# A change to a kernel

A Trainium2 kernel in Tile. Each change is traced through the code before it is run; then its result is given, and at the end why.

## The kernel

This version passes the check below. Parts that the changes do not touch are left out, as marked.

~~~python
from contextlib import ExitStack
import concourse.bass as bass
import concourse.tile as tile
from concourse import mybir
from concourse._compat import with_exitstack
F32 = mybir.dt.float32
F32R = mybir.dt.float32r
BF16 = mybir.dt.bfloat16
I32 = mybir.dt.int32
AF = mybir.ActivationFunctionType
ALU = mybir.AluOpType
AX = mybir.AxisListType
PSUM = bass.MemoryType.PSUM
P = 128
LN_EPS = 1e-5
NORM_EPS = 1e-5
ROUND = 1.5 * 2.0**14
ROUND2 = 1.5 * 2.0**24
BIG = 2.0**120
F_MAX = 2.0**36
E_MAX = 2.0**98
NLV = 7
SF = 0
SE = NLV + 1
NSLOT = NLV + 2
def _tables():
    import numpy as np
    i = np.arange(P)[:, None]
    t = np.arange(P)[None, :]
    cum = np.zeros((P, 4, P), np.float32)
    cum[:, 0] = i <= t
    cum[:, 1] = -1.0 * (i > t)
    cum[:, 2] = 1.0
    cum[:, 3] = -1.0
    fi, gi = i % 64, t % 64
    pick = np.where(fi == gi, 1.0, 0.0) - np.where(fi < gi, 1.0, 0.0)
    pick = np.where(fi == 63, np.where(gi == 63, 0.0, -1.0), pick)
    pick = np.where(i // 64 == t // 64, pick, 0.0) * BIG
    tri = np.zeros((P, NSLOT, P), np.float32)
    am = np.zeros((P, NLV + 1, P), np.float32)
    tri[:, SF] = i > t
    tri[:, SE] = i <= t
    am[:, 0] = (i == t) & (t % 2 == 0)
    for lv in range(1, NLV + 1):
        n = 1 << lv
        h = n // 2
        late = t % n >= h
        ref = t // n * n + (h if lv == 1 else h - 1)
        tri[:, lv] = np.where(late, (i > ref) & (i <= t), (i > t) & (i <= ref))
        am[:, lv] = late & (i // n == t // n) & ((i % n < h) | ((lv == 1) & (i == t)))
    return {
        "cum": cum,
        "causal": (i <= t).astype(np.float32),
        "pick": pick.astype(np.float32),
        "ident": np.eye(P, dtype=np.float32),
        "tri": tri,
        "am": am,
    }
def _late(ap, lv):
    names = "abc"[: len(ap.shape) - 1]
    outer = " ".join(names)
    h = 1 if lv == 0 else 1 << (lv - 1)
    v = ap.rearrange(f"{outer} (n u h) -> {outer} n u h", u=2, h=h)
    idx = tuple([slice(None)] * (len(names) + 1) + [0 if lv == 0 else 1])
    return v[idx]
@with_exitstack
def macaron_kernel(
    ctx: ExitStack,
    tc: tile.TileContext,
    x: bass.AP,
    wq: bass.AP,
    wk: bass.AP,
    wv: bass.AP,
    wf: bass.AP,
    g_norm_w: bass.AP,
    wo: bass.AP,
    m1: bass.AP,
    m2: bass.AP,
    mb: bass.AP,
    w1: bass.AP,
    w2: bass.AP,
    b2: bass.AP,
    cum_d: bass.AP,
    causal_d: bass.AP,
    pick_d: bass.AP,
    ident_d: bass.AP,
    tri_d: bass.AP,
    am_d: bass.AP,
    out: bass.AP,
):
    nc = tc.nc
    NB, T, DM = x.shape
    H, DK = 4, 64
    NP = H // 2
    NCH = T // P
    KC = DM // P
    D1, D2 = mb.shape
    FF = D1 * D2
    NFC = FF // P
    DL = m1.shape[1]
    TU = 2 * P
    NU = T // TU
    G = 512 // D2
    def bc(ap, axis, n):
        a = ap.unsqueeze(axis)
        shape = list(a.shape)
        shape[axis] = n
        return a.to_broadcast(shape)
    cp = ctx.enter_context(tc.tile_pool(name="const", bufs=1))
    fast = ctx.enter_context(ExitStack())
    def pool(stack, name, bufs=1, psum=False):
        if psum:
            return stack.enter_context(tc.tile_pool(name=name, bufs=bufs, space=PSUM))
        return stack.enter_context(tc.tile_pool(name=name, bufs=bufs))
    fp, sp, kp = (pool(fast, n) for n in ("ffn", "seq", "chunk"))
    ps_m, ps_f, ps_a, ps_s = (
        pool(fast, n, k, True) for n, k in (("ps_m", 2), ("ps_f", 2), ("ps_a", 3), ("ps_s", 1))
    )
    xs = {}
    def load_x(b):
        t = sp.tile([P, NCH, DM], F32, tag="x", name=f"x_{b}", bufs=4)
        nc.sync.dma_start(out=t, in_=x[b].rearrange("(c p) d -> p c d", p=P))
        xs[b] = t
    def split(name, shape, src_load, tag, pool, bufs=1):
        st = pool.tile(shape, F32, tag=tag, name=f"st_{name}", bufs=bufs)
        src_load(st)
        hl = cp.tile([shape[0], 2] + shape[1:], F32R, tag=name, name=f"{name}_hl")
        nc.scalar.copy(hl[:, 0], st)
        nc.vector.tensor_sub(hl[:, 1], st, hl[:, 0])
        return hl
    ident = cp.tile([P, P], F32, tag="ident", name="ident")
    nc.sync.dma_start(out=ident, in_=ident_d)
    load_x(0)
    m1_hl = split(
        "m1", [P, KC, 2, DL],
        lambda st: [
            nc.sync.dma_start(out=st[:, :, u, :], in_=m1.rearrange("(kc p) l -> p kc l", p=P))
            for u in range(2)
        ], "xT", fp, 3,
    )
    m2_st = fp.tile([P, FF], F32, tag="hT", name="m2_st", bufs=2)
    for u in range(2):
        nc.sync.dma_start(out=m2_st[u * DL : (u + 1) * DL], in_=m2.rearrange("l a b -> l (a b)"))
    m2_a = cp.tile([P, FF], F32R, tag="m2a", name="m2_a")
    nc.scalar.copy(m2_a, m2_st)
    m2_b = cp.tile([DL + 2, FF], F32R, tag="m2b", name="m2_b")
    nc.vector.tensor_sub(m2_b[0:DL], m2_st[0:DL], m2_a[0:DL])
    mb_st = fp.tile([DL + 2, FF], F32, tag="hT", name="mb_st", bufs=2)
    mb_hi = fp.tile([DL + 2, FF], F32R, tag="eqT", name="mb_hi", bufs=3)
    for r in range(2):
        nc.sync.dma_start(
            out=mb_st[DL + r : DL + r + 1], in_=mb.rearrange("a b -> (a b)").unsqueeze(0)
        )
    rows = slice(DL, DL + 2)
    nc.scalar.copy(mb_hi[rows], mb_st[rows])
    sel = cp.tile([DL + 2, 1], F32, tag="sel", name="sel")
    nc.sync.dma_start(out=sel[rows], in_=ident_d[1:3, 2:3])
    nc.vector.scalar_tensor_tensor(
        m2_b[rows], mb_st[rows], sel[rows], mb_hi[rows], ALU.mult, ALU.subtract
    )
    sgn = cp.tile([DL + 2, 1], F32, tag="sgn", name="sgn")
    nc.vector.tensor_scalar(sgn[rows], sel[rows], 2.0, -1.0, ALU.mult, ALU.add)
    nc.vector.tensor_scalar(m2_b[rows], m2_b[rows], sgn[rows], None, ALU.mult)
    pick_f = kp.tile([P, P], F32, tag="aw", name="pick_f", bufs=5)
    nc.scalar.dma_start(out=pick_f, in_=pick_d)
    pick = cp.tile([P, P], BF16, tag="pick", name="pick")
    nc.vector.tensor_copy(pick, pick_f)
    w1_hl = split(
        "w1", [P, KC, FF],
        lambda st: nc.scalar.dma_start(out=st, in_=w1.rearrange("(kc p) a b -> p kc (a b)", p=P)),
        "hT", fp, 2,
    )
    w2_v = w2.rearrange("b (c u) m -> u b c m", u=2)
    w2_hl = split(
        "w2", [P, NFC, DM],
        lambda st: [
            nc.scalar.dma_start(out=st[u * D2 : (u + 1) * D2], in_=w2_v[u]) for u in range(2)
        ], "hT", fp, 2,
    )
    hb2 = cp.tile([P, DM], F32, tag="hb2", name="hb2")
    nc.scalar.dma_start(out=hb2, in_=b2.unsqueeze(0).to_broadcast([P, DM]))
    nc.vector.tensor_scalar_mul(hb2, hb2, 0.5)
    def proj(w):
        return lambda st: nc.sync.dma_start(out=st, in_=w.rearrange("(kc p) e -> p kc e", p=P))
    wq_hl = split("wq", [P, KC, DM], proj(wq), "qT", sp)
    wk_hl = split("wk", [P, KC, DM], proj(wk), "kT", sp)
    def load_vf(st):
        nc.sync.dma_start(out=st[:, :, 0:DM], in_=wv.rearrange("(kc p) e -> p kc e", p=P))
        nc.sync.dma_start(out=st[:, :, DM:], in_=wf.rearrange("(kc p) e -> p kc e", p=P))
    wvf_hl = split("wvf", [P, KC, 2 * DM], load_vf, "v", sp)
    gw = cp.tile([P, 1], F32, tag="gw", name="gw")
    for u in range(2):
        nc.sync.dma_start(out=gw[u * DK : (u + 1) * DK], in_=g_norm_w.unsqueeze(1))
    def load_wo(st):
        nc.sync.dma_start(out=st, in_=wo.rearrange("(kc p) e -> p kc e", p=P))
        nc.vector.tensor_scalar(st, st, gw, None, ALU.mult)
    wo_hl = split("wo", [P, KC, DM], load_wo, "ktok", sp)
    cum_st = sp.tile([P, 4, P], F32, tag="L", name="cum_st")
    nc.sync.dma_start(out=cum_st, in_=cum_d)
    cum = cp.tile([P, 4, P], F32R, tag="cum", name="cum")
    nc.scalar.copy(cum, cum_st)
    causal = cp.tile([P, P], F32, tag="causal", name="causal")
    nc.sync.dma_start(out=causal, in_=causal_d)
    one = cp.tile([P, 1], F32, tag="one", name="one")
    nc.gpsimd.memset(one, 1.0)
    eighth = cp.tile([P, 2], F32, tag="eighth", name="eighth")
    nc.gpsimd.memset(eighth[:, 0:1], 0.125)
    nc.gpsimd.memset(eighth[:, 1:2], -0.125)
    nc.scalar.preload_act_table_set("natural_log_exp_and_others")
    run = cp.tile([P, 8], F32, tag="run", name="run")
    nc.gpsimd.memset(run, 0.0)
    eqs, lr2s = [], []
    for n in range(2):
        t = cp.tile([P, D1, D2], BF16, tag=f"eq{n}", name=f"eq{n}")
        nc.gpsimd.memset(t.rearrange("p g d -> p (g d)"), 1.0)
        eqs.append(t)
        t = cp.tile([DL + 2, TU], F32R, tag=f"lr2{n}", name=f"lr2{n}")
        nc.gpsimd.memset(t.bitcast(F32), 1.0)
        lr2s.append(t)
    st = ps_s.tile([P, 2, NP, 2, DK], F32, tag="st", name="st")
    nc.vector.memset(st.rearrange("p i a u m -> p (i a u m)"), 0.0)
    def inv_sqrt(pool, var, n, scale, eps, name):
        v = pool.tile([P, n], F32, tag="rs_v", name=f"rsv_{name}", bufs=2)
        nc.vector.tensor_scalar(v, var, scale, eps, ALU.mult, ALU.add)
        return newton(pool, v, n, name)
    def newton(pool, v, n, name):
        y = pool.tile([P, n], F32, tag="rs_y", name=f"rsy_{name}", bufs=2)
        a = pool.tile([P, n], F32, tag="rs_a", name=f"rsa_{name}", bufs=2)
        nc.scalar.activation(y, v, AF.Ln)
        nc.scalar.activation(y, y, AF.Exp, scale=-0.5)
        nc.vector.tensor_mul(a, y, y)
        nc.vector.scalar_tensor_tensor(a, a, -0.5, v, ALU.mult, ALU.mult)
        nc.vector.scalar_tensor_tensor(y, a, 1.5, y, ALU.add, ALU.mult)
        return y
    def norm(xt, pool, name):
        st = pool.tile([P, NCH, 6], F32, tag="ln_st", name=f"st_{name}", bufs=2)
        mv = pool.tile([P, NCH, 2], F32, tag="ln_mv", name=f"mv_{name}", bufs=2)
        for c in range(NCH):
            nc.vector.bn_stats(st[:, c, :], xt[:, c, :])
            nc.vector.bn_aggr(mv[:, c, :], st[:, c, :])
        return mv, inv_sqrt(pool, mv[:, :, 1], NCH, 1.0, LN_EPS, name)
    def norm_transposed(xt, mv, rstd, c0, hi, lo, psum, tag, name):
        pt = psum.tile([P, KC, 2, P], F32, tag=tag, name=f"pxT_{name}")
        for n in range(2):
            c = c0 + n
            xn = kp.tile([P, DM], F32, tag="xn", name=f"xn_{name}_{c}", bufs=2)
# ... lines 247 to 251 left out
        ptv = pt.rearrange("p k n t -> p k (n t)")
        nc.scalar.copy(hi, ptv)
        nc.vector.tensor_sub(lo, ptv, hi)
    def mm3(o, ws, xs_, first=True, last=True, **kw):
        n = len(ws)
        for i in range(n):
            (wh, wl), (xh, xl) = ws[i], xs_[i]
            for j, (a, b_) in enumerate(((wh, xh), (wh, xl), (wl, xh))):
                nc.tensor.matmul(
                    o, a, b_, start=(first and i == 0 and j == 0),
                    stop=(last and i == n - 1 and j == 2), **kw,
                )
    n_eq, n_lr = [0], [0]
    def ffn_a(unit):
        xt, name, u, lnorm = unit["x"], unit["name"], unit["u"], unit["norm"]
        if u == 0:
            lnorm.append(norm(xt, fp, name))
            yield 0
        mv, rstd = lnorm[0]
        c0 = u * 2
        nm = f"{name}_{u}"
        xT = fp.tile([P, 2, KC, TU], F32R, tag="xT", name=f"xT_{nm}", bufs=3)
        unit["xT"] = xT
        norm_transposed(xt, mv, rstd, c0, xT[:, 0], xT[:, 1], ps_m, "ps", nm)
        nc.gpsimd.tensor_add(xt[:, c0 : c0 + 2, :], xt[:, c0 : c0 + 2, :], bc(hb2, 1, 2))
        yield 440
        pl = ps_m.tile([P, TU], F32, tag="ps", name=f"pl_{nm}")
# ... lines 279 to 283 left out
        lr = fp.tile([P, TU], F32R, tag="lr", name=f"lr_{nm}", bufs=2)
# ... lines 285 to 290 left out
        eqT = fp.tile([P, NFC, TU], BF16, tag="eqT", name=f"eqT_{nm}", bufs=3)
        unit["eqT"] = eqT
        for n in range(2):
            eq = eqs[n_eq[0] % 2]
            n_eq[0] += 1
            for hf in range(FF // 512):
                pm = ps_m.tile([P, G, D2], F32, tag="ps", name=f"pm_{nm}_{n}_{hf}")
                pmf = pm.rearrange("p g d -> p (g d)")
                cols = slice(hf * 512, (hf + 1) * 512)
                tok = slice(n * P, (n + 1) * P)
                nc.tensor.matmul(pmf, lr[:, tok], m2_a[:, cols], start=True, stop=False)
                nc.tensor.matmul(pmf, lr2[:, tok], m2_b[:, cols], start=False, stop=True)
                mx = fp.tile([P, G], F32, tag="mx", name=f"mx_{nm}_{n}_{hf}", bufs=2)
                nc.vector.tensor_reduce(mx, pm, AX.X, ALU.max)
                nc.vector.tensor_tensor(
                    eq[:, hf * G : (hf + 1) * G, 0 : D2 - 1], pm[:, :, 0 : D2 - 1],
                    bc(mx, 2, D2 - 1), ALU.is_equal,
                )
                yield 432
            nc.sync.dma_start_transpose(
                out=eqT[:, :, n * P : (n + 1) * P], in_=eq.rearrange("p g d -> p (g d)")
            )
    def ffn_w1(unit):
        xT, eqT = unit["xT"], unit["eqT"]
        nm = f"{unit['name']}_{unit['u']}"
        hT = fp.tile([P, 2, NFC, TU], F32R, tag="hT", name=f"hT_{nm}", bufs=2)
        unit["hT"] = hT
        for f2 in range(0, NFC, 2):
            pd = ps_f.tile([P, 2, TU], F32, tag="ps", name=f"pd_{nm}_{f2}")
            for i in range(2):
                fc = f2 + i
                fcols = slice(fc * P, (fc + 1) * P)
                nc.tensor.matmul(pd[:, i, :], pick, eqT[:, fc, :], start=True, stop=False)
                mm3(
                    pd[:, i, :],
                    [(w1_hl[:, 0, kc, fcols], w1_hl[:, 1, kc, fcols]) for kc in range(KC)],
                    [(xT[:, 0, kc], xT[:, 1, kc]) for kc in range(KC)], first=False,
                )
            hi, lo = hT[:, 0, f2 : f2 + 2, :], hT[:, 1, f2 : f2 + 2, :]
            nc.scalar.activation(hi, pd, AF.Relu)
            nc.vector.scalar_tensor_tensor(lo, pd, 0.0, hi, ALU.max, ALU.subtract)
            yield 1530
    def ffn_w2(unit):
        xt, hT, c0 = unit["x"], unit["hT"], unit["u"] * 2
        nm = f"{unit['name']}_{unit['u']}"
        po = ps_f.tile([P, 2, DM], F32, tag="ps", name=f"po_{nm}")
# ... lines 337 to 343 left out
        nc.vector.scalar_tensor_tensor(
            xt[:, c0 : c0 + 2, :], po, 0.5, xt[:, c0 : c0 + 2, :], ALU.mult, ALU.add
        )
        if unit["last"]:
            b = unit["b"]
            nc.sync.dma_start(
                out=out[b].rearrange("(c p) d -> p c d", p=P)[:, c0 : c0 + 2, :],
                in_=xt[:, c0 : c0 + 2, :],
            )
    def project_out(xt, o, rs, name):
        o_v = o.rearrange("p c (h e) -> p (c h) e", e=DK)
        oT = sp.tile([P, 2, KC, T], F32R, tag="X", name=f"oT_{name}")
        for u in range(NU):
            hs = slice(u * 2 * H, (u + 1) * 2 * H)
            nc.vector.tensor_tensor(o_v[:, hs], o_v[:, hs], bc(rs[:, hs], 2, DK), ALU.mult)
            pt = ps_a.tile([P, KC, 2, P], F32, tag="ps", name=f"poT_{name}_{u}")
# ... lines 360 to 369 left out
        for u in range(NU):
            py = ps_a.tile([P, 2, DM], F32, tag="ps", name=f"py_{name}_{u}")
# ... lines 372 to 381 left out
    def attention(b):
# ... lines 383 to 385 left out
        X = sp.tile([P, 2, KC, T], F32R, tag="X", name=f"X_{b}")
# ... lines 387 to 392 left out
        kT = sp.tile([P, NP, T], F32, tag="kT", name=f"kT_{b}")
        qT = sp.tile([P, NP, T], F32, tag="qT", name=f"qT_{b}")
        v = sp.tile([P, NCH, DM], F32, tag="v", name=f"v_{b}")
        L = sp.tile([P, NCH, DM], F32, tag="L", name=f"L_{b}")
        sums = sp.tile([P, 8], F32, tag="sums", name=f"sums_{b}", bufs=2)
        n_sum = NCH
        def project(w_hl, is_q, pr):
            cols = slice(pr * P, (pr + 1) * P)
            pp = ps_a.tile([P, T], F32, tag="ps", name=f"pqk_{b}_{pr}_{is_q}")
# ... lines 402 to 405 left out
            sg = sp.tile([P, T], F32, tag="sg", name=f"sg_{b}_{pr}_{is_q}", bufs=1)
# ... lines 407 to 409 left out
            if is_q:
                nc.vector.scalar_tensor_tensor(
                    qT[:, pr, :], pp, DK**-0.5, sg, ALU.mult, ALU.mult
                )
            else:
                nc.vector.tensor_mul(kT[:, pr, :], pp, sg)
        for c in range(NCH):
            pvf = ps_a.tile([P, 2 * DM], F32, tag="ps", name=f"pvf_{b}_{c}")
# ... lines 418 to 422 left out
            nc.scalar.activation(
                L[:, c, :], pvf[:, DM:], AF.Exp, scale=-1.0, accum_out=sums[:, c : c + 1]
            )
            nc.scalar.copy(v[:, c, :], pvf[:, 0:DM])
            yield 1300
        for pr in range(NP):
            project(wk_hl, False, pr)
            yield 1300
        for pr in range(NP):
# ... lines 432 to 434 left out
        Lhl = sp.tile([P, 2, NCH, DM], F32R, tag="X", name=f"Lhl_{b}")
# ... lines 436 to 443 left out
        ktok = sp.tile([P, NCH, DM], F32, tag="ktok", name=f"ktok_{b}")
        for c2 in range(0, NCH, 2):
            pk = ps_a.tile([P, 2, DM], F32, tag="ps", name=f"pk_{b}_{c2}")
# ... lines 447 to 454 left out
        ep = sp.tile([P, NCH, DM], F32, tag="ep", name=f"ep_{b}")
        sd = sp.tile([P, NCH, DM], F32, tag="sd", name=f"sd_{b}")
# ... lines 457 to 459 left out
        ):
            pc = ps_a.tile([P, 2, DM], F32, tag="ps", name=f"pc_{b}_{len(terms[0])}")
# ... lines 462 to 469 left out
            hl = sp.tile([P, 2, 2, DM], F32, tag="t1", name=f"hl_{b}_{len(terms[0])}")
# ... lines 471 to 473 left out
            for d, sign in ((e, -0.125), (g, 0.125)):
                t = sp.tile([P, 2, DM], F32, tag="sg", name=f"el_{b}_{len(terms[0])}_{sign}")
# ... lines 476 to 485 left out
        o = sp.tile([P, NCH, DM], F32, tag="t1", name=f"o_{b}")
        lsum = sp.tile([P, NCH, H], F32, tag="lsum", name=f"lsum_{b}", bufs=2)
        sts = [None]
        for c in range(NCH - 1):
# ... lines 490 to 498 left out
            t = kp.tile([P, 2, NP, P], F32, tag="sts", name=f"sts_{b}_{c}", bufs=2)
# ... lines 500 to 502 left out
        def block(c):
# ... lines 504 to 520 left out
            def token_pairs(k_, q_, name):
                res = []
                for u in range(2):
                    r = slice(u * DK, (u + 1) * DK)
                    pp = ps_a.tile([P, NP, P], F32, tag="ps", name=f"p{name}_{nm}_{u}")
# ... lines 526 to 529 left out
                    m = kp.tile([P, NP, P], F32, tag="aw", name=f"{name}_{nm}_{u}", bufs=5)
# ... lines 531 to 534 left out
            psd = ps_a.tile([P, NP, P], F32, tag="ps", name=f"psd_{nm}")
            for pr in range(NP):
                nc.tensor.transpose(psd[:, pr, :], sd[:, c, pr * P : (pr + 1) * P], ident)
            sdT = kp.tile([P, NP, P], F32, tag="sdT", name=f"sdT_{nm}", bufs=2)
            nc.scalar.copy(sdT, psd)
            yield 1090
            px = ps_a.tile([P, DM], F32, tag="ps", name=f"px_{nm}")
            by_pairs(px, a, sd, qT[:, :, tok], 0)
            p = kp.tile([P, H, DK], F32, tag="p", name=f"p_{nm}", bufs=2)
            pf = p.rearrange("p h m -> p (h m)")
            nc.vector.tensor_mul(pf, px, ep[:, c, :])
            nmx = kp.tile([P, H], F32, tag="nmx", name=f"nmx_{nm}", bufs=2)
# ... lines 547 to 554 left out
            ppT = ps_a.tile([P, NP, P], F32, tag="ps", name=f"ppT_{nm}")
            for pr in range(NP):
                nc.tensor.transpose(ppT[:, pr, :], pf[:, pr * P : (pr + 1) * P], ident)
            pT = kp.tile([P, NP, P], F32, tag="pT", name=f"pT_{nm}", bufs=2)
# ... lines 559 to 562 left out
            po = ps_a.tile([P, DM], F32, tag="ps", name=f"poa_{nm}")
# ... lines 564 to 566 left out
        live = [block(c) for c in range(NCH)]
        order = [live[0]]
# ... lines 569 to 579 left out
        sq = sp.tile([P, NCH, DM], F32, tag="ep", name=f"sq_{b}")
        nc.gpsimd.tensor_mul(sq, o, o)
        ss = sp.tile([P, NCH * H], F32, tag="ss", name=f"ss_{b}", bufs=2)
# ... lines 583 to 586 left out
        l2 = sp.tile([P, NCH * H], F32, tag="l2", name=f"l2_{b}", bufs=2)
# ... lines 588 to 592 left out
    def attention_any(xt):
        mv, rstd = norm(xt, sp, "any")
        X = sp.tile([P, 2, KC, T], F32R, tag="X", name="X")
        for u in range(NU):
            tok = slice(u * TU, (u + 1) * TU)
            norm_transposed(
                xt, mv, rstd, 2 * u, X[:, 0, :, tok], X[:, 1, :, tok], ps_a, "ps", f"any{u}"
            )
        kT = sp.tile([P, NP, T], F32, tag="kT", name="kT")
        for pr in range(NP):
            cols = slice(pr * P, (pr + 1) * P)
            for w_hl in (wq_hl, wk_hl):
                pp = ps_a.tile([P, 512], F32, tag="ps", name="pqk")
# ... lines 606 to 609 left out
                sg = sp.tile([P, T], F32, tag="sg", name="sg")
                nc.scalar.activation(sg, pp, AF.Exp, scale=-1.0)
                nc.vector.tensor_scalar_add(sg, sg, 1.0)
                nc.vector.reciprocal(sg, sg)
                if w_hl is wk_hl:
                    nc.vector.tensor_mul(kT[:, pr, :], pp, sg)
                    continue
                for u in range(2):
                    r = slice(u * DK, (u + 1) * DK)
# ... lines 619 to 623 left out
        v = sp.tile([P, NCH, DM], F32, tag="v", name="v")
        g8 = sp.tile([P, NCH, DM], F32, tag="g8", name="g8")
        s = sp.tile([P, NCH, DM], F32, tag="s", name="s")
        for c in range(NCH):
            pvf = ps_a.tile([P, 512], F32, tag="ps", name="pvf")
# ... lines 629 to 639 left out
        nc.scalar.activation(s, g8, AF.Exp, scale=0.125)
        nc.vector.tensor_scalar(s, s, -1.0, 1.0, ALU.mult, ALU.add)
        sT = sp.tile([P, NP, T], F32, tag="sT", name=f"sT", bufs=1)
        k = sp.tile([P, NCH, DM], F32, tag="k", name=f"k", bufs=1)
        for pr in range(NP):
            pt = ps_a.tile([P, 512], F32, tag="ps", name=f"psT_{pr}")
# ... lines 646 to 650 left out
        for c2 in range(0, NCH - 1, 2):
            pk = ps_a.tile([P, 2, DM], F32, tag="ps", name=f"pk_{c2}")
# ... lines 653 to 659 left out
        o = sp.tile([P, NCH, DM], F32, tag="o", name=f"o", bufs=1)
        hk = hv = None
        for c in range(NCH):
            tok = slice(c * P, (c + 1) * P)
            first_c, last_c = c == 0, c == NCH - 1
            nm = c
            d = kp.tile([P, NSLOT * DM + P], F32, tag="d", name=f"d_{nm}", bufs=1)
            for s0 in range(0, NSLOT, 2):
                pd = ps_a.tile([P, 512], F32, tag="ps", name=f"pdl_{nm}_{s0}")
                n = min(2, NSLOT - s0)
                for i in range(n):
                    nc.tensor.matmul(
                        pd[:, i * DM : (i + 1) * DM], tri[:, s0 + i, :], g8[:, c, :],
                        start=True, stop=True,
                    )
                w = n * DM
                if n == 1:
                    for h in range(H):
                        u, pr = h % 2, h // 2
                        nc.tensor.matmul(
                            pd[u * DK : (u + 1) * DK, w + pr * DK : w + (pr + 1) * DK],
                            ones, g8[:, c, h * DK : (h + 1) * DK], start=True, stop=True,
                        )
                    w += P
# ... lines 684 to 688 left out
            dT = kp.tile([P, NP, NLV + 1, P], F32, tag="dT", name=f"dT_{nm}", bufs=1)
            for pr in range(NP):
                for hf in range(2):
                    pd = ps_a.tile([P, 512], F32, tag="ps", name=f"pdT_{nm}_{pr}_{hf}")
                    nc.tensor.matmul(
                        pd, g8[:, c, pr * P : (pr + 1) * P],
                        tri[:, 1 + 4 * hf : 5 + 4 * hf, :].rearrange("p s t -> p (s t)"),
                        start=True, stop=True,
                    )
                    nc.scalar.activation(
# ... lines 699 to 701 left out
            sd = kp.tile([P, NLV + 1, DM], F32, tag="sd", name=f"sd_{nm}", bufs=1)
            nc.gpsimd.tensor_mul(sd, dd[:, 0 : NLV + 1, :], bc(s[:, c, :], 1, NLV + 1))
            sdT = kp.tile([P, NP, NLV, P], F32, tag="sdT", name=f"sdT_{nm}", bufs=1)
            nc.gpsimd.tensor_mul(sdT, dT[:, :, 0:NLV, :], bc(sT[:, :, tok], 2, NLV))
            pa = ps_a.tile([P, H, P], F32, tag="ps", name=f"pa_{nm}")
            for pr in range(NP):
                nc.tensor.matmul(
                    pa[:, 2 * pr : 2 * pr + 2, :], kT[:, pr, tok], q_bd[:, pr, c, :, :],
                    start=True, stop=True,
                )
            for l0 in range(0, NLV + 1, 2):
                a = kp.tile([P, 2, H, P], F32, tag="a", name=f"a_{nm}_{l0}", bufs=2)
# ... lines 714 to 716 left out
                px = ps_a.tile([P, 2, DM], F32, tag="ps", name=f"px_{nm}_{l0}")
                for h in range(H):
                    hc = slice(h * DK, (h + 1) * DK)
                    if l0 == 0:
                        nc.tensor.matmul(
                            px[:, 0, hc], a[:, 0, h, :], s[:, c, hc], start=True, stop=False
                        )
                        nc.tensor.matmul(
                            px[:, 0, hc], a[:, 1, h, :], sd[:, 1, hc], start=False, stop=True
                        )
                        if not first_c:
                            nc.tensor.matmul(
                                px[:, 1, hc], q_bd[:, h // 2, c, h % 2, :], hk[:, h // 2, :],
                                start=True, stop=True,
                            )
                    else:
                        for i in range(2):
                            nc.tensor.matmul(
                                px[:, i, hc], a[:, i, h, :], sd[:, l0 + i, hc],
                                start=True, stop=True,
                            )
                if l0 == 0:
                    nc.scalar.copy(dd[:, 1, :], px[:, 0, :])
                    if not first_c:
                        nc.vector.tensor_mul(dd[:, SE, :], dd[:, SE, :], px[:, 1, :])
                else:
                    nc.vector.tensor_mul(dd[:, l0 : l0 + 2, :], dd[:, l0 : l0 + 2, :], px)
            n = 3 if first_c else 4
            nc.gpsimd.tensor_add(dd[:, 1 : 1 + n, :], dd[:, 1 : 1 + n, :], dd[:, 5 : 5 + n, :])
            nc.gpsimd.tensor_add(dd[:, 1:3, :], dd[:, 1:3, :], dd[:, 3:5, :])
            p = kp.tile([P, H, DK], F32, tag="p", name=f"p_{nm}", bufs=2)
            pf = p.rearrange("p h m -> p (h m)")
            nc.gpsimd.tensor_add(pf, dd[:, 1, :], dd[:, 2, :])
            mx = kp.tile([P, H], F32, tag="amx", name=f"amx_{nm}", bufs=2)
            nc.vector.tensor_reduce(mx, p, AX.X, ALU.max)
            nc.vector.tensor_tensor(p, p, bc(mx, 2, DK), ALU.subtract)
            nc.scalar.activation(pf, pf, AF.Exp)
            sm = kp.tile([P, H], F32, tag="asm", name=f"asm_{nm}", bufs=2)
            nc.vector.tensor_reduce(sm, p, AX.X, ALU.add)
            nc.vector.reciprocal(sm, sm)
            nc.vector.tensor_tensor(p, p, bc(sm, 2, DK), ALU.mult)
            ppT = ps_a.tile([P, NP, P], F32, tag="ps", name=f"ppT_{nm}")
            for pr in range(NP):
                nc.tensor.transpose(ppT[:, pr, :], pf[:, pr * P : (pr + 1) * P], ident)
            pT = kp.tile([P, NP, P], F32, tag="pT", name=f"pT_{nm}", bufs=1)
            nc.scalar.copy(pT, ppT)
            end = kp.tile([P, NP], F32, tag="end", name=f"end_{nm}", bufs=2)
            nc.vector.tensor_copy(end, dT[:, :, NLV, P - 1])
            nc.vector.tensor_mul(dT[:, :, 1:, :], dT[:, :, 1:, :], bc(pT, 2, NLV))
            pat = p_at[c % 2]
            for l0 in range(0, NLV + 1, 4):
                pw = ps_r.tile([P, H, 4, P // 2], F32, tag="pw", name=f"pw_{nm}_{l0}")
                for lv in range(l0, l0 + 4):
                    h_lv = 1 if lv == 0 else 1 << (lv - 1)
                    for pr in range(NP):
                        for u in range(2):
                            r = slice(u * DK, (u + 1) * DK)
                            lhsT = sT[r, pr, tok] if lv == 0 else sdT[r, pr, lv - 1, :]
                            rhs = dT[r, pr, lv - 1, :] if lv > 1 else pT[r, pr, :]
                            nc.tensor.matmul(
                                pw[:, 2 * u + pr, lv - l0, :].rearrange(
                                    "p (n h) -> p n h", h=h_lv
                                ),
                                lhsT, _late(rhs, lv), start=True, stop=True,
                            )
                    nc.vector.copy_predicated(
# ... lines 783 to 786 left out
            po = ps_a.tile([P, DM], F32, tag="ps", name=f"poa_{nm}")
            for pr in range(NP):
                if not first_c:
                    nc.tensor.matmul(
                        po[:, pr * P : (pr + 1) * P], dT[:, pr, NLV, :], hv[:, pr, :],
                        start=True, stop=False,
                    )
                for u in range(2):
                    hc = slice((2 * pr + u) * DK, (2 * pr + u + 1) * DK)
                    nc.tensor.matmul(
                        po[:, hc], pat[:, 2 * u + pr, :], v[:, c, hc],
                        start=first_c, stop=(first_c or u == 1),
                    )
            nc.scalar.copy(o[:, c, :], po)
            if not last_c:
                pu = ps_a.tile([P, 4, DK], F32, tag="ps", name=f"pu_{nm}")
                for h in range(H):
                    hc = slice(h * DK, (h + 1) * DK)
                    r = slice((h % 2) * DK, (h % 2 + 1) * DK)
                    nc.tensor.matmul(
                        pu[r, h // 2, :], k[:, c, hc], sd[:, SF, hc], start=True, stop=True
                    )
                    nc.tensor.matmul(
                        pu[r, 2 + h // 2, :], sd[:, SF, hc], v[:, c, hc], start=True, stop=True
                    )
                hk_n = kp.tile([P, NP, DK], F32, tag="hk", name=f"hk_{nm}", bufs=2)
                hv_n = hv_bd[c % len(hv_bd)]
                if first_c:
                    nc.vector.tensor_copy(hk_n, pu[:, 0:2, :])
                else:
                    nc.vector.tensor_mul(hk_n, hk, d_end.rearrange("p (a m) -> p a m", a=NP))
                    nc.vector.tensor_add(hk_n, hk_n, pu[:, 0:2, :])
                for u in range(2):
                    r = slice(u * DK, (u + 1) * DK)
                    if first_c:
                        nc.vector.tensor_copy(hv_n[r, :, r], pu[r, 2:4, :])
                        continue
                    for pr in range(NP):
                        nc.vector.scalar_tensor_tensor(
                            hv_n[r, pr, r], hv[r, pr, r], end[r, pr : pr + 1],
                            pu[r, 2 + pr, :], ALU.mult, ALU.add,
                        )
                hk, hv = hk_n, hv_n
        ss = sp.tile([P, NCH * H], F32, tag="ss", name="ss")
        sq = sp.tile([P, NCH, DM], F32, tag="s", name="sq")
        nc.gpsimd.tensor_mul(sq, o, o)
        nc.vector.tensor_reduce(
            ss, sq.rearrange("p c (h e) -> p (c h) e", e=DK), AX.X, ALU.add
        )
        for _ in project_out(xt, o, inv_sqrt(sp, ss, NCH * H, 1.0 / DK, NORM_EPS, "o"), "any"):
            pass
    def units(name, b, last):
        lnorm = []
        return [
            {"x": xs[b], "b": b, "name": f"{name}{b}", "u": u, "norm": lnorm, "last": last}
            for u in range(NU)
        ]
    def chain(*gens):
        for g in gens:
            yield from g
    def merge(*streams):
        live = [[0.0, total, g] for total, g in streams if total]
        while live:
            s_ = min(live, key=lambda z: z[0] / z[1])
            r_ = next(s_[2], None)
            if r_ is None:
                live.remove(s_)
            else:
                s_[0] += r_ + 1.0
    A_COST = 440 + 650 + 4 * 432
    B_COST = 4 * 1530 + 2 * 2620
    ATT_COST = 36000
    pend = []
    def ffn_b(unit):
        g1 = ffn_w1(unit)
        g2 = ffn_w2(pend.pop(0)) if pend else iter(())
        for i in range(4):
            yield next(g1)
            if i % 2 == 1:
                r_ = next(g2, None)
                if r_ is not None:
                    yield r_
        for r_ in chain(g1, g2):
            yield r_
        pend.append(unit)
    def flush_b():
        while pend:
            yield from ffn_w2(pend.pop(0))
    def run_a(us):
        for u in us:
            yield from ffn_a(u)
    def run_b(us, flush):
        for u in us:
            yield from ffn_b(u)
        if flush:
            yield from flush_b()
    def ffn_stream(parts):
        for ub, ua in parts:
            live = []
            if ub:
                live.append([0.0, B_COST * len(ub), run_b(ub, False)])
            if ua:
                live.append([0.0, A_COST * len(ua), run_a(ua)])
            while live:
                s_ = min(live, key=lambda z: z[0] / z[1])
                r_ = next(s_[2], None)
                if r_ is None:
                    live.remove(s_)
                else:
                    s_[0] += r_ + 1.0
                    yield r_
    if NB > 1:
        load_x(1)
    fu = {0: units("f", 0, False)}
    for _ in run_a(fu[0]):
        pass
    if NB > 1:
        fu[1] = units("f", 1, False)
    for _ in ffn_stream([(fu[0], fu.get(1))]):
        pass
    for _ in flush_b():
        pass
    for b in range(NB):
        parts = []
        n = 0
        gu = units("g", b - 1, True) if b > 0 else None
        if b + 2 < NB:
            load_x(b + 2)
            fu[b + 2] = units("f", b + 2, False)
        parts.append((fu.get(b + 1), gu))
        parts.append((gu, fu.get(b + 2)))
        cost = sum(B_COST * len(u or ()) + A_COST * len(a or ()) for u, a in parts)
        merge((ATT_COST, attention(b)), (cost, ffn_stream(parts)))
        if pend and not pend[0]["last"]:
            for _ in flush_b():
                pass
    for _ in flush_b():
        pass
    gu = units("g", NB - 1, True)
    for _ in run_a(gu):
        pass
    for _ in run_b(gu, True):
        pass
    over = sp.tile([P, 8], F32, tag="sums", name="over", bufs=2)
    nc.vector.tensor_scalar(over[:, 0:NCH], run[:, 0:NCH], F_MAX, None, ALU.is_gt)
    nc.vector.tensor_scalar(over[:, NCH:], run[:, NCH:], E_MAX, None, ALU.is_gt)
    any_ = cp.tile([P, 1], F32, tag="any", name="any_")
    nc.vector.tensor_reduce(any_, over, AX.X, ALU.add)
    pn = ps_a.tile([1, 1], F32, tag="ps", name="pn")
    nc.tensor.matmul(pn, any_, one, start=True, stop=True)
    again = cp.tile([1, 1], I32, tag="again", name="again")
    nc.vector.tensor_copy(again, pn)
    fast.close()
    redo = nc.values_load(
        again[0:1, 0:1], min_val=0, max_val=8 * P
    )
    with tc.If(redo > 0), ExitStack() as slow:
        rp = pool(slow, "redo")
        tri = rp.tile([P, NSLOT, P], F32, tag="tri", name="tri")
        nc.sync.dma_start(out=tri, in_=tri_d)
        am = rp.tile([P, NLV + 1, P], F32, tag="am", name="am")
        nc.sync.dma_start(out=am, in_=am_d)
        ones = rp.tile([P, DK], F32, tag="ones", name="ones")
        nc.gpsimd.memset(ones, 1.0)
        q_bd = rp.tile([P, NP, NCH, 2, P], F32, tag="qbd", name="q_bd")
        nc.gpsimd.memset(q_bd.rearrange("p a c u t -> p (a c u t)"), 0.0)
        p_at, hv_bd = [], []
        for n in range(2):
            t = rp.tile([P, H, P], F32, tag=f"pat{n}", name=f"p_at{n}")
            nc.gpsimd.memset(t.rearrange("p h t -> p (h t)"), 0.0)
            p_at.append(t)
        for n in range(3):
            t = rp.tile([P, NP, P], F32, tag=f"hvbd{n}", name=f"hv_bd{n}")
            nc.gpsimd.memset(t.rearrange("p h t -> p (h t)"), 0.0)
            hv_bd.append(t)
        with tc.For_i(0, NB) as b:
            xt = rp.tile([P, NCH, DM], F32, tag="x", name="x_any")
            def rows_of(ap):
                return ap[bass.ds(b, 1)].rearrange("o (c p) d -> p (o c) d", p=P)
            nc.sync.dma_start(out=xt, in_=rows_of(x))
            def ffn_any(name):
                nonlocal fp, kp, ps_m, ps_f
                lnorm = []
                with ExitStack() as stack:
                    fp, kp = pool(stack, f"{name}_f"), pool(stack, f"{name}_k")
                    ps_m, ps_f = (pool(stack, f"{name}_{i}", 2, True) for i in "mf")
                    for u in range(NU):
                        unit = {"x": xt, "name": name, "u": u, "norm": lnorm, "last": False}
                        for g in (ffn_a(unit), ffn_w1(unit), ffn_w2(unit)):
                            for _ in g:
                                pass
            ffn_any("any_f")
            with ExitStack() as stack:
                sp, kp = pool(stack, "any_s"), pool(stack, "any_c")
                ps_a, ps_r = pool(stack, "any_a", 3, True), pool(stack, "any_r", 1, True)
                attention_any(xt)
            ffn_any("any_g")
            nc.sync.dma_start(out=rows_of(out), in_=xt)
_INS = [
    "L0_attn_x", "L0_attn_Wq", "L0_attn_Wk", "L0_attn_Wv", "L0_attn_Wf", "L0_attn_g_norm_w",
    "L0_attn_Wo", "L0_ffn_m1", "L0_ffn_m2", "L0_ffn_mb", "L0_ffn_w1", "L0_ffn_w2", "L0_ffn_b2",
]
def kernel(**inputs):
    import numpy as np
    import concourse.bacc as bacc
    from concourse.bass_utils import run_bass_kernel_spmd
    nc = bacc.Bacc("TRN2", target_bir_lowering=False, num_devices=1)
    arrays, args = {}, []
    named = [(name, inputs[name]) for name in _INS] + list(_tables().items())
    for name, a in named:
        a = np.ascontiguousarray(a)
        arrays[f"in_{name}_dram"] = a
        dt = mybir.dt.from_np(a.dtype)
        args.append(nc.dram_tensor(f"in_{name}_dram", a.shape, dt, kind="ExternalInput").ap())
    shape = arrays["in_L0_attn_x_dram"].shape
    args.append(nc.dram_tensor("out_0_dram", shape, F32, kind="ExternalOutput").ap())
    with tile.TileContext(nc) as tc:
        macaron_kernel(tc, *args)
    r = run_bass_kernel_spmd(nc, [arrays], core_ids=[0])
    return r.results[0]["out_0_dram"]
~~~

## The check

Each version is built for the chip and then run in the instruction-level simulator with its race detector on. The run must end, and the outputs must be finite and agree with the reference within bounds. A version can fail by a data race, a semaphore race, a deadlock, NaN or inf, wrong values, a read of memory that it has not written, or a refusal by the build. The simulator fills memory that was never written with NaN and refuses most reads of bytes that still belong to an earlier tile. Tile gives a tile its slot at its first write; tiles of one tag take their slots in the order in which the code first writes them, while other ready work may be reordered; a deadlock over slots is found when the kernel is built.

## Change 1, to the kernel above

~~~diff
--- before.py
+++ after.py
@@ -63,6 +63,162 @@
     v = ap.rearrange(f"{outer} (n u h) -> {outer} n u h", u=2, h=h)
     idx = tuple([slice(None)] * (len(names) + 1) + [0 if lv == 0 else 1])
     return v[idx]
+class _Engine:
+    def __init__(self, plan, name, real):
+        self.plan, self.name, self.real = plan, name, real
+    def __getattr__(self, method):
+        def record(*args, **kw):
+            self.plan.record(self.name, method, getattr(self.real, method), args, kw)
+        return record
+class Plan:
+    LATENCY = 70.0
+    DMA_LATENCY = 2000.0
+    def __init__(self, nc):
+        self.ops = []
+        self.preds = []
+        self.rank = []
+        self.touched = {}
+        self.users = {}
+        self.slots = {}
+        self.at = None
+        for name in ("tensor", "vector", "scalar", "gpsimd", "sync"):
+            setattr(self, name, _Engine(self, name, getattr(nc, name)))
+    @staticmethod
+    def free_range(ap):
+        dims = list(ap.ap)
+        row = dims[0][0]
+        first = ap.offset % row if row else ap.offset
+        return first, first + sum(abs(s) * (n - 1) for s, n in dims[1:])
+    @staticmethod
+    def width(ap):
+        n = 1
+        for k in list(ap.shape)[1:]:
+            n *= k
+        return n
+    def cost(self, engine, method, out, ins, kw, accum):
+        if engine == "sync":
+            return 60.0
+        if method in ("memset", "preload_act_table_set"):
+            return 200.0
+        n = max(self.width(a) for a in [out, *ins] if a is not None)
+        in_psum = any(a.space == PSUM for a in [out, *ins])
+        ptrs = sum(self.width(a) == 1 for a in ins) + accum
+        if engine == "tensor":
+            k = self.width(out)
+            if method == "transpose":
+                return 110.0
+            if out.dtype == F32 and ins[0].dtype == F32:
+                if list(out.shape)[0] > 64:
+                    return max(212.0, k * 4 / 2.4 + 5)
+                return k * 4 / 4.8 + 25
+            return max(100.0 if ins[0].dtype == F32R else 56.0, k / 2.4 + 2.5)
+        if engine == "vector":
+            if method in ("tensor_copy", "tensor_scalar", "tensor_scalar_mul") and not in_psum:
+                return n / 1.92 + 50 + 50 * ptrs
+            return n / 0.96 + 68
+        if engine == "scalar":
+            return n / 1.2 + (51 if in_psum else 93) + 93 * ptrs
+        if method == "tensor_scalar":
+            return n * 0.85 + 100
+        return n * 2.1 + 90
+    def record(self, engine, method, call, args, kw):
+        i = len(self.ops)
+        is_ap = lambda a: isinstance(a, bass.AP)
+        aps = [a for a in args if is_ap(a)] + [a for k, a in kw.items() if k != "out" and is_ap(a)]
+        outs, ins = [], []
+        if "out" in kw:
+            outs.append(kw["out"])
+            ins = aps
+        elif aps:
+            outs.append(aps[0])
+            ins = aps[1:]
+        accum = kw.get("accum_out")
+        if accum is not None:
+            outs.append(accum)
+            ins = [a for a in ins if a is not accum]
+        preds = set()
+        for ap, writes in [(a, False) for a in ins] + [(a, True) for a in outs]:
+            if ap.space not in (PSUM, bass.MemoryType.SB):
+                continue
+            t = ap.tensor.name
+            lo, hi = (0, 1 << 30) if ap.space == PSUM else self.free_range(ap)
+            if t not in self.touched:
+                self.touched[t] = []
+                self.users[t] = set()
+                meta = ap.tensor
+                fifo = self.slots.setdefault(meta.tag, [])
+                n = meta.tag_meta.bufs
+                if len(fifo) >= n:
+                    preds |= self.users[fifo[len(fifo) - n]]
+                fifo.append(t)
+            kept = []
+            for lo2, hi2, w2, j in self.touched[t]:
+                if (writes or w2) and lo <= hi2 and lo2 <= hi:
+                    preds.add(j)
+                    if writes and lo <= lo2 and hi2 <= hi:
+                        continue
+                kept.append((lo2, hi2, w2, j))
+            kept.append((lo, hi, writes, i))
+            self.touched[t] = kept
+            self.users[t].add(i)
+        preds.discard(i)
+        dur = self.cost(engine, method, outs[0] if outs else None, ins, kw, accum is not None)
+        self.ops.append((engine, call, args, kw, dur))
+        self.preds.append(preds)
+        self.rank.append(i)
+    def order(self):
+        import heapq
+        n = len(self.ops)
+        succ = [[] for _ in range(n)]
+        left = [len(p) for p in self.preds]
+        for i, p in enumerate(self.preds):
+            for j in p:
+                succ[j].append(i)
+        names = ["tensor", "vector", "scalar", "gpsimd", "sync"]
+        idx = {e: k for k, e in enumerate(names)}
+        clock = [0.0] * len(names)
+        avail = [[] for _ in names]
+        future = [[] for _ in names]
+        ready = [0.0] * n
+        start = [0.0] * n
+        for i in range(n):
+            if not left[i]:
+                heapq.heappush(future[idx[self.ops[i][0]]], (0.0, self.rank[i], i))
+        done = 0
+        while done < n:
+            best, at = None, None
+            for k in range(len(names)):
+                if avail[k]:
+                    s = clock[k]
+                elif future[k]:
+                    s = max(clock[k], future[k][0][0])
+                else:
+                    continue
+                if at is None or s < at:
+                    best, at = k, s
+            k = best
+            while future[k] and future[k][0][0] <= at:
+                _, r, i = heapq.heappop(future[k])
+                heapq.heappush(avail[k], (r, i))
+            _, i = heapq.heappop(avail[k])
+            start[i] = at
+            dur = self.ops[i][4]
+            clock[k] = at + dur
+            end = at + dur + (self.DMA_LATENCY if k == 4 else 0)
+            for j in succ[i]:
+                kj = idx[self.ops[j][0]]
+                ready[j] = max(ready[j], end + (0.0 if kj == k and k != 4 else self.LATENCY))
+                left[j] -= 1
+                if not left[j]:
+                    heapq.heappush(future[kj], (ready[j], self.rank[j], j))
+            done += 1
+        self.start = start
+        return sorted(range(n), key=lambda i: (start[i], i))
+    def issue(self, tc):
+        with tc.manual_schedule():
+            for i in self.order():
+                _, call, args, kw, _ = self.ops[i]
+                call(*args, **kw)
 @with_exitstack
 def macaron_kernel(
     ctx: ExitStack,
@@ -88,7 +244,7 @@
     am_d: bass.AP,
     out: bass.AP,
 ):
-    nc = tc.nc
+    nc = plan = Plan(tc.nc)
     NB, T, DM = x.shape
     H, DK = 4, 64
     NP = H // 2
@@ -936,6 +1092,8 @@
     nc.tensor.matmul(pn, any_, one, start=True, stop=True)
     again = cp.tile([1, 1], I32, tag="again", name="again")
     nc.vector.tensor_copy(again, pn)
+    plan.issue(tc)
+    nc = tc.nc
     fast.close()
     redo = nc.values_load(
         again[0:1, 0:1], min_val=0, max_val=8 * P
~~~

### Trace

Step 1. Hunks in order.
- New `_Engine`: each `nc.<engine>.<method>(...)` becomes a call to `plan.record`; nothing is emitted.
- New `Plan`: `free_range`, `width`, `cost`, `record` (predecessors from tensor names, free ranges and slots per `meta.tag`), `order` (list scheduling by cost), `issue` (calls the real methods inside `tc.manual_schedule()`).
- `nc = plan = Plan(tc.nc)`: the whole fast path records, with pools ffn, seq, chunk, const, ps_m 2, ps_f 2, ps_a 3, ps_s 1.
- `plan.issue(tc)` and `nc = tc.nc` stand before `fast.close()`; `values_load` and the redo section use the real object.

Step 2. Rebinding. The closures `ffn_a`, `norm` and others read `nc` as a closure variable, so after `nc = tc.nc` the redo path emits directly. `again` is written by a recorded `tensor_copy`, and `plan.issue(tc)` emits it before `values_load`. The slow path is unchanged.

Step 3. Are operands classified correctly? `out=` or the first AP is the output, the rest are inputs, and `accum_out` moves to the outputs. For `nc.scalar.activation(L[:, c, :], pvf[:, DM:], AF.Exp, scale=-1.0, accum_out=sums[...])` this gives outs L and sums, ins pvf. `preload_act_table_set` has no AP, gets cost 200 and no predecessors, and only moves a table load. DRAM operands are skipped; inputs are only read and `out` slices are disjoint per unit. Whether tiles carry `space`, `tensor.tag` and `tag_meta` is unknown behaviour of the builder.

Step 4. Does dropping covered entries lose an edge? `m2_b[0:DL]` and then `m2_b[rows]` have the same free range 0..FF-1 on different partitions. The second write takes the first as predecessor, then drops it. A later reader depends on the second, which depends on the first. The chain holds transitively. In-place operations add themselves, and `preds.discard(i)` removes that.

Step 5. Does `order` respect edges? `ready[j]` is at least `end` of each predecessor and every duration is positive, so `start[j] > start[i]`. Items enter `avail` only with ready at most `at`, and the clock is then at or past it. Sorting by start keeps every recorded edge. Accumulation groups in one PSUM tensor use range 0..2^30, so all writes to one tile remain in program order. Two PSUM reads get no edge, but real calls still pass through dependency tracking; no unsynchronised bank access is seen.

Step 6. Slot edges. `fifo = self.slots.setdefault(meta.tag, [])`, `n = meta.tag_meta.bufs`, `preds |= self.users[fifo[len(fifo) - n]]`. The key is the tag alone, with no pool. Which tiles carry tag "ps"? `pm`, `pl` and `pxT` from ps_m (2 slots), `pd` and `po` from ps_f (2), `pvf`, `pqk`, `pk`, `pc`, `px`, `psd` and others from ps_a (3). A pool keeps slots per its own tag; if `meta.tag` is the string passed to `tile()`, one fifo mixes three pools.

Step 7. First trips by hand. `run_a(fu[0])` touches only ps_m: pxT, pl, pm_0, pm_1, and so on. With n = 2, the third tile depends on the users of the first. The fifo is pure there and correct.

Step 8. Middle trip. `ffn_stream([(fu[0], fu.get(1))])` interleaves `ffn_b` of one batch with `ffn_a` of the next (for NB > 1). By cost over each stream's total, a stretch reads pm_1, pd, pm_2, po, pm_3. Take pm_3: the entry two back is pm_2, in ps_m, while the two live slots belong to pm_1 and pm_2, so the needed edge is to pm_1's users. The edge to pm_2 implies much of this by vector order, not by slot rule. Take po: n = 2, two back is that pd, and its true partner (two ps_f tiles back) is not named at all. With attention merged in, pm may land on a `pvf` or `px` instead, and ps_a tiles with n = 3 may land on `pm` or `pd`. So the edge "the old occupant's reads come before the new tile's first write" is missing for many tiles.

Step 9. Can the planned order break the slot limit? A pm pair costs the tensor engine about 430 ns by `k / 2.4 + 2.5`, while `tensor_reduce` and `is_equal` on 512 columns cost about 600 ns each by `n / 0.96 + 68`. The tensor engine runs ahead whenever no edge holds it. A third ps_m tile can then be written, in the sorted list, before the vector reads of the first. `manual_schedule` fixes each engine's part of that list, so the third tile's first write needs a slot whose release hangs on an instruction placed after it. The former scheduler could emit the read first; this one cannot if the read stands, in the vector engine's order, behind work that depends on what follows that write. In that case it is a slot deadlock at build.

Step 10. A second gap of the same kind: `self.users` is copied when the new tile is first touched. At b=1, g0 unit 1 stays in `pend`, since `pend[0]["last"]` is true and no flush occurs. At b=2, `load_x(4)` is recorded if NB > 4, with the users of x_0 so far, but the pending `ffn_w2` that reads x_0 and stores it comes later. With `bufs=4` x_4 takes the place of x_0, so the DMA can be planned ahead of the last x_0 use. NB is not printed, so this remains conditional.

Step 11. Tags "rs_v", "rs_y", "rs_a", "ln_st", "ln_mv" are shared by fp and sp, both `bufs=2`; the same mixing applies during the merge. Tags "X", "ep", "t1" and "kT" live in one pool, are reused in sequence, and get proper edges.

Step 12. Out-of-order first writes inside one pool: with a correct fifo, tile k would follow tile k-n's users and the live count would stay at n. That argument needs a pure fifo, which step 8 denies for "ps".

Step 13. Space: no tile is added. Left-out lines are not guessed at; printed ones suffice for the tags.

Step 14. Weighing. Data edges are sound, so wrong values or uninitialised reads are unlikely. Slot edges are keyed without the pool and taken too early, while the order is frozen. The first failure forecast is a slot deadlock found at build. The main doubt is whether `meta.tag` already distinguishes pools and whether NB is at most 4; either unknown going the other way would favour a pass.

Verdict before the run: it deadlocks (chance of passing: 42 in 100).

### Result

The version deadlocked.

~~~text
DeadlockException: Deadlock detected!
Tile mv_f2_288 (needed by I-7142, InstBNStatsAggregate from kernel.py::221) is waiting for a slot of tag 'ln_mv' of pool 'ffn' (bufs=2); all of that tag's slots are held by mv_f0_119, mv_f1_156.
If the tiles on a line above must be live at the same time, raise bufs= for their tag or give some of them another tag.
  line 1161, in kernel: with tile.TileContext(nc) as tc:
~~~

## Trying a fix

The message says that the first write of `mv_f2_288` finds both `ln_mv` slots of pool `ffn` still held by `mv_f0_119` and `mv_f1_156`. `record` adds slot predecessors only to the first recorded toucher, here `bn_aggr` for c = 0. The writes for c = 1 to 3 cover other free ranges, as do their `bn_stats`, so neither kind gets an edge to it. Once `x_2` has landed, `order` may place them before readers of either old tile. The fault is `preds |= self.users[fifo[len(fifo) - n]]` inside the first-touch branch. Every user of the new tile needs every user of one old occupant before it. The same lines mix pools and miss users recorded later, as steps 6 and 10 say. Building the edges in `order`, one chain per slot, mends all three; a rule inside `record` cannot know later users.

~~~diff
--- before.py
+++ after.py
@@ -147,8 +147,5 @@
                 self.users[t] = set()
                 meta = ap.tensor
-                fifo = self.slots.setdefault(meta.tag, [])
-                n = meta.tag_meta.bufs
-                if len(fifo) >= n:
-                    preds |= self.users[fifo[len(fifo) - n]]
+                fifo = self.slots.setdefault(id(meta.tag_meta), [meta.tag_meta])
                 fifo.append(t)
             kept = []
@@ -169,4 +166,13 @@
     def order(self):
         import heapq
+        for meta, *tiles in self.slots.values():
+            held = []
+            for t in tiles:
+                if len(held) >= meta.bufs:
+                    old = min(held, key=lambda k: max(self.users[k]))
+                    held.remove(old)
+                    for i in self.users[t]:
+                        self.preds[i] |= self.users[old]
+                held.append(t)
         n = len(self.ops)
         succ = [[] for _ in range(n)]
~~~

Each slot becomes a serial chain, so at most `bufs` tiles of a tag are live anywhere in the fixed list, also when writes to disjoint ranges move. The old tile with the earliest last use is chosen, so edges against recording order arise only where every occupant is used later. The risks are a cycle through such edges, and `tag_meta` not being one object per pool and tag. No space is added; a race in the new order could still show. Chance of passing: 72 in 100.

The patched version passed the check.

The run confirms that the patched list passes the check; the patched version was not run on a chip. It cures the slot fault and keeps the hand-written scheduler and its frozen list, though the new edges can change the order in that list. The three mends ran together, so none of them is proven alone. "mix pools" is a guess, since the plain string in `meta.tag` is unverified. `order` still lacks a report for a cycle.

## Why change 1 failed

The deciding rule is that a tile's first write needs a free slot of its tag and pool. It is stated with the check and seen in the message. With each engine's order frozen, an operation that can come first in its tile must therefore not stand, on its engine, ahead of a user of the slot's old tile or of work that such a user needs.

Before the change these lines were protected because Tile chose the order while it handed out slots: it could take a ready read that frees a slot before the write that waited for one. `manual_schedule` removes that choice within each engine.

On a chip. The build stops while the instructions are being ordered, so no program exists and nothing reaches a chip.

The trace in hindsight. The verdict was right, but mainly by a wrong cause: steps 8 and 9 blame "ps" tiles mixed across pools, while the message names `ln_mv`. Step 9 did see rightly that a frozen list can place a first write before the slot's release. Step 11 did name `ln_mv`, but only for the mixing of pools. Step 14 rests its main doubt on `meta.tag` and NB, yet the missing edges for c = 1 to 3 need neither mixed pools nor an NB above 4.

Step 11, "get proper edges", gives too little ground: `kT[:, 0, :]` and `kT[:, 1, :]` are disjoint, and only the first recorded gets the slot edge directly; the second follows it only through the `sg` tiles. Step 12, "tile k would follow tile k-n's users", is false for the same reason, even with a pure fifo.

Step 8 rested on a guess about `meta.tag`, which the runs leave open. The patched version no longer needs it, as it keys on the `tag_meta` object; that this is one object per pool and tag is not shown in the printed code. It also orders step 10's late users; whether NB exceeds 4 stays open.

To carry over. When a hand-written scheduler freezes instruction order, check that every operation able to be a tile's first write, such as writes to disjoint chunks, waits for all users of the slot's old tile, including those recorded later.
